# A change to a kernel

A Trainium2 kernel in Tile. Each change is traced through the code before it is run; then its result is given, and at the end why.

## The inputs

The reference program's inputs, by name, type and shape:

~~~text
L0_attn_x: float32 [4, 2048, 512]
L0_attn_mu_r: float32 [512]
L0_attn_mu_k: float32 [512]
L0_attn_mu_v: float32 [512]
L0_attn_wkv_w: float32 [512]
L0_attn_wkv_u: float32 [512]
L0_attn_Wr: float32 [512, 512]
L0_attn_Wk: float32 [512, 512]
L0_attn_Wv: float32 [512, 512]
L0_attn_Wo: float32 [512, 512]
L0_ffn_W1: float32 [2048, 512]
L0_ffn_W2: float32 [512, 2048]
L0_ffn_W3: float32 [2048, 512]
~~~

## The kernel

This version passes the check below. Parts that the changes do not touch are left out, as marked.

~~~python
from contextlib import ExitStack
import concourse.bass as bass
import concourse.tile as tile
from concourse import mybir
from concourse.bass import ds, ts
from concourse._compat import with_exitstack
F32 = mybir.dt.float32
AF = mybir.ActivationFunctionType
ALU = mybir.AluOpType
PSUM = bass.MemoryType.PSUM
DRAM = bass.MemoryType.DRAM
P = 128
H = 512
TB = 2 * H
TP = TB // P
OFF = 4
EPS = 1e-5
PP0 = -1e38
class InOrder:
    def __init__(self, tc, engine):
        self.tc, self.engine = tc, engine
    def __getattr__(self, op):
# ... lines 23 to 41 left out
):
    nc = tc.nc
    NT, C = x.shape
    F = 2 * w2.shape[1] * P
    NB = C // P
    KH = NB // 2
    NF = F // P
    NR = (NF + NB) // 2
    QR = NR // 2
    n_blocks = NT // TB
    per_batch = n_blocks // n_batch
    pe, dve, act, pool, sp = (InOrder(tc, e) for e in (nc.tensor, nc.vector, nc.scalar, nc.gpsimd, nc.sync))
    const = ctx.enter_context(tc.tile_pool(name="const", bufs=1))
    ring_a = ctx.enter_context(tc.tile_pool(name="ring_a", bufs=3))
    small = ctx.enter_context(tc.tile_pool(name="small", bufs=2))
    ps = ctx.enter_context(tc.tile_pool(name="ps", bufs=1, space=PSUM))
    dram = ctx.enter_context(tc.tile_pool(name="dram", bufs=1, space=DRAM))
    part_w = dram.tile([3 * KH + NF, P, 7, KH, P], F32, name="part_w")
    down_w = dram.tile([2, 7, KH, P, QR, P], F32, name="down_w")
    deep_w = dram.tile([5, 7, P, QR, P], F32, name="deep_w")
    stat_d = dram.tile([n_blocks, 2, TB], F32, name="stat_d")
    right = const.tile([P, 2, NR, TB], F32, name="right")
    xnT = const.tile([P, NB, OFF + TB], F32, name="xnT")
    tf = const.tile([P, 4, KH, H], F32, name="tf")
    k_sb, v_sb = (const.tile([P, NB, TB], F32, name=n) for n in ("k_sb", "v_sb"))
    pieces_w = const.tile([P, 8, QR, P], F32, name="pieces_w")
    sa, sb = (const.tile([P, OFF + TB], F32, name=n) for n in ("sa", "sb"))
    e1b, e1 = (const.tile([P, TB], F32, name=n) for n in ("e1b", "e1"))
    banks = [ps.tile([P, H], F32, name=f"bank{b}") for b in range(8)]
    turn = [0]
    NP = NF // 2
    def unit(j):
        return right[:, j // NP, j % NP, :]
    def r_of(h):
# ... lines 76 to 79 left out
        flat = pieces_w[:, 4 * (n % 2) : 4 * (n % 2) + 4].rearrange("p u q c -> p (u q c)")
# ... lines 81 to 85 left out
    def bank():
        turn[0] += 1
        return banks[(turn[0] - 1) % 8]
    x_tok = k_sb.rearrange("p b t -> p (b t)").rearrange("p (t c) -> p t c", c=C)
    spread = v_sb[:, 0:2, :]
    stage = [v_sb[:, 2 + s // 2, ts(s % 2, H)] for s in range(4)]
    u2_of = [e1b[:, ts(g, H)] for g in range(KH)]
    x22_of = [e1[:, ts(g, H)] for g in range(KH)]
    mix_of = {1: tf.rearrange("p f k t -> p (f k t)").rearrange("p (b t) -> p b t", t=TB)}
    mix_of[2], mix_of[0] = right[:, 0, 0:NB, :], right[:, 0, NB : 2 * NB, :]
    t4_of = {kind: unit(NP + n) for n, kind in enumerate((1, 2, 0))}
    vec = const.tile([P, 5, NB], F32, name="vec")
    omm = const.tile([P, 3, NB], F32, name="omm")
    weff = const.tile([P, NB], F32, name="weff")
    had_sb, eye_sb, ones = (const.tile([P, P], F32, name=n) for n in ("had_sb", "eye_sb", "ones"))
    neg_half = const.tile([P, TP], F32, name="neg_half")
    carry = const.tile([P, NB, 3], F32, name="carry")
    def load_tokens(i):
        sp.dma_start(out=x_tok, in_=x[ds(i * TB, TB), :].rearrange("(p t) c -> p t c", p=P))
    def load_channels(i, t0=0, n=TB):
        dst = xnT[:, :, OFF + t0 : OFF + t0 + n]
        sp.dma_start(out=dst, in_=xT[:, ds(i * TB + t0, n)].rearrange("(b p) t -> p b t", p=P))
    def token_statistics(key, tok):
        m = tok.shape[1]
        st = small.tile([P, TP, nc.vector.BN_STATS_DIM], F32, tag="st", name=f"st_{key}")
        mv = small.tile([P, TP, nc.vector.BN_AGGR_DIM], F32, tag="mv", name=f"mv_{key}")
        rs = small.tile([P, 2, TP], F32, tag="rs", name=f"rs_{key}")
        for t in range(m):
            dve.bn_stats(out=st[:, t, :], in_=tok[:, t, :])
        for t in range(m):
            dve.bn_aggr(out=mv[:, t, :], in_=st[:, t, :])
        dve.tensor_scalar(rs[:, 0, 0:m], mv[:, 0:m, 1], EPS, None, ALU.add)
        pool.tensor_tensor(rs[:, 0, 0:m], rs[:, 0, 0:m], neg_half[:, 0:m], ALU.pow)
        dve.scalar_tensor_tensor(rs[:, 1, 0:m], mv[:, 0:m, 0], -1.0, rs[:, 0, 0:m], ALU.mult, ALU.mult)
        return rs
    def statistics(i):
        rs = token_statistics(i, x_tok)
        sp.dma_start(out=stat_d[i].rearrange("s (p t) -> p s t", p=P), in_=rs)
        sp.dma_start(out=spread, in_=stat_d[i].unsqueeze(0).to_broadcast([P, 2, TB]))
    def token_before(i):
        if i % per_batch == 0:
            dve.memset(xnT[:, :, OFF - 1 : OFF], 0.0)
        else:
            dve.tensor_copy(xnT[:, :, OFF - 1 : OFF], xnT[:, :, OFF + TB - 1 : OFF + TB])
    def normalize():
        for b in range(NB):
            for s, op in ((0, ALU.mult), (1, ALU.add)):
                xb = xnT[:, b, OFF : OFF + TB]
                dve.tensor_tensor(xb, xb, spread[:, s, :], op)
                yield
    HT = H // P
    def load_first_tokens(t, m):
        src = x[ds(t * P, m * P), :].rearrange("(t p) c -> p t c", p=P)
        sp.dma_start(out=x_tok[:, t : t + m, :], in_=src)
    def first_statistics(half):
        return token_statistics(f"f{half}", x_tok[:, half * HT : (half + 1) * HT, :])
    def first_diagonals(half, rs):
        diag = v_sb[:, half, :].rearrange("p (s t q) -> p s t q", s=2, q=P)
        for t in range(HT):
            dve.tensor_scalar(diag[:, 0, t], eye_sb, rs[:, 0, t : t + 1], None, ALU.mult)
            act.activation(diag[:, 1, t], eye_sb, AF.Copy, scale=rs[:, 1, t : t + 1])
        return diag
    def first_spread(diag):
# ... lines 149 to 152 left out
        return pts
    def first_normalized(half, pts):
        for b in range(NB + 1):
            if b < NB:
# ... lines 157 to 160 left out
            if b:
                mix_here(1, b - 1, half * H, H)
    def mix_before(kind, b, t0=0, n=TB):
        m, before = mix_of[kind][:, b, t0 : t0 + n], xnT[:, b, OFF - 1 + t0 : OFF - 1 + t0 + n]
        act.activation(m, before, AF.Copy, scale=omm[:, kind, b : b + 1])
    def mix_here(kind, b, t0=0, n=TB):
        m, here = mix_of[kind][:, b, t0 : t0 + n], xnT[:, b, OFF + t0 : OFF + t0 + n]
        dve.scalar_tensor_tensor(m, here, vec[:, kind, b : b + 1], m, ALU.mult, ALU.add)
    def mixed_block(kind, b):
        mix_before(kind, b)
        mix_here(kind, b)
    def mixed(kind):
        for b in range(NB):
            mixed_block(kind, b)
    def load_square(i, kind):
        t = half_ring({1: 0, 2: 1, 0: 0}[kind], NB, C)
        sp.dma_start(out=t, in_=wrkv[kind])
        return t
    def projected(kind, w, h, half):
        pt = bank()
# ... lines 181 to 189 left out
    def wkv(h):
# ... lines 191 to 194 left out
        tt, stt, scan, copy = dve.tensor_tensor, dve.scalar_tensor_tensor, dve.tensor_tensor_scan, dve.tensor_copy
# ... lines 196 to 235 left out
        yield
    def quarters(m, first):
        return [m[:, kh * KH : (kh + 1) * KH, first + t * H : first + (t + 1) * H] for kh in range(2) for t in range(2)]
    def by_tile(t):
        return t.rearrange("p (k t) -> p k t", t=H)
    b11, b12, b21, b22 = quarters(xnT, OFF)
    t1, t2, t3, t4 = (tf[:, n] for n in range(4))
    def token_forms():
        sub = ALU.subtract
        pool.tensor_tensor(t1, b12, b11, sub)
        pool.tensor_tensor(t2, b22, t1, sub)
        pool.tensor_tensor(t3, b22, b12, sub)
        pool.tensor_tensor(t4, b21, t2, sub)
    def mix_forms(kind):
        m11, m12, m21, m22 = quarters(mix_of[kind], 0)
        if kind == 1:
            f1, f2 = (by_tile(s[:, OFF : OFF + TB]) for s in (sa, sb))
        else:
            slot = half_ring({2: 1, 0: 0}[kind], 2, KH, H)
            f1, f2 = slot[:, 0], slot[:, 1]
        f4 = by_tile(t4_of[kind])
        right_of[kind] = (m11, m21, m22, f1, f2, m12, f4)
        for out, x, y in ((f1, m12, m11), (f2, m22, f1), (m12, m22, m12), (f4, m21, f2)):
            dve.tensor_tensor(out, x, y, ALU.subtract)
            yield
    right_of = {"up": (b11, b21, b22, t1, t2, t3, t4)}
    def seven(key, w, right, tail, on11, on22, on12):
        m11, m21, m22, f1, f2, f3, f4 = right
        def product(pt, form, right, start):
            for b in range(KH):
                pe.matmul(
# ... lines 267 to 269 left out
        s5 = small.tile([P, H], F32, tag="s5", name=f"s5_{key}")
        pa, pf, pb, pc, pd = (bank() for _ in range(5))
# ... lines 272 to 289 left out
        sub = ALU.subtract
# ... lines 291 to 294 left out
    def forms_in(t):
        seven_forms([t[:, n] for n in range(3, 7)], *(t[:, n] for n in range(4)))
    def load_parts(i, n):
        t = ring_a.tile([P, 7, KH, P], F32, tag="a", name=f"part_{i}_{n}")
        if is_first(i, n):
            sp.dma_start(out=t[:, 0:4], in_=wpart[n])
            forms_in(t)
        else:
            sp.dma_start(out=t, in_=part_w[n])
        return t
# ... lines 305 to 309 left out
    def projected_pair(i, n, w, tail, hook):
        keep_parts(i, n, w)
        kind, g = (1, 2, 0)[n // KH], n % KH
        d11, d12, d21, d22 = (row_of(kind, mh * KH + g)[:, ts(t, H)] for mh in range(2) for t in range(2))
        def out(d, p):
            if kind == 0:
                act.activation(d, p, AF.Tanh, scale=0.5)
            else:
                act.copy(d, p)
        def on11(pa):
            out(d11, pa)
            hook()
        def on22(pa, pb, s5):
            dve.tensor_tensor(d22, pb, s5, ALU.add)
            hook()
        def on12(pc, s5):
            dve.tensor_tensor(d12, pc, s5, ALU.add)
            hook()
        pb, pc, pd = seven(f"{i}_r{n}", w, right_of[kind], tail, on11, on22, on12)
        left = [lambda: out(d21, pd)]
        if kind == 0:
            left += [lambda: out(d22, d22), lambda: out(d12, d12)]
        return left
    def up(i, j, w, tail, step):
        keep_parts(i, 3 * KH + j, w)
        h0, h1 = unit(j)[:, 0:H], unit(j)[:, H:TB]
        def on11(pa):
            act.activation(h0, pa, AF.Tanh, scale=0.5)
        def on22(pa, pb, s5):
            dve.scalar_tensor_tensor(h0, h0, 1.0, pa, ALU.add, ALU.mult)
            step()
            dve.tensor_tensor(pb, pb, s5, ALU.add)
        def on12(pc, s5):
            dve.tensor_tensor(pc, pc, s5, ALU.add)
            step()
        pb, pc, pd = seven(f"{i}_{j}", w, right_of["up"], tail, on11, on22, on12)
        return (
            lambda: act.activation(h1, pc, AF.Tanh, scale=0.5),
            lambda: dve.tensor_tensor(h0, h0, pd, ALU.mult),
            lambda: dve.scalar_tensor_tensor(h1, h1, 1.0, pc, ALU.add, ALU.mult),
            lambda: dve.tensor_tensor(h1, h1, pb, ALU.mult),
        )
# ... lines 352 to 355 left out
    def fold_products(n, m):
        left = []
        for part in (fold[a][:, ts(k, C)] for a in range(n, m) for k in range(2)):
            pt = bank()
            pe.matmul(pt, lhsT=had_sb, rhs=part, start=True, stop=True)
            left.append((part, pt))
        return left
    def fold_evict(left):
        for part, pt in left:
            act.mul(part, pt, 0.5 / float(F) ** 0.5)
    def fold_butterflies():
        at, spare = list(fold), e1
# ... lines 368 to 382 left out
        return sorted(enumerate(at), key=lambda p: p[1] is not e1)
    def down_parts(n):
        t = half_ring(n, 7, KH, P)
        if n >= NP:
            sp.dma_start(out=t[:, 0:4], in_=wo[n - NP])
        return t
    def down_forms(j, at, t):
        n, a = at[j] if j < NP else (j, None)
        def keep(form, src):
            far = down_w[n // QR, form : form + src.shape[1], :, :, n % QR, :]
            sp.dma_start(out=far.rearrange("f g p c -> p (f g) c"), in_=src.rearrange("p f g c -> p (f g) c"))
# ... lines 394 to 397 left out
        forms_in(t)
        return lambda: keep(0, t)
    PARTS = ((0, 0), (1, 0), (1, 1), (0, 1))
    DEEP = (1, 4, 6, 5, 2)
    def deep_forms(m):
        t = pieces_w[:, 0:7]
        for n, (rh, g) in enumerate(PARTS):
            sp.dma_start(out=t[:, n], in_=down_w[rh, DEEP[m], g])
        forms_in(t)
        return t
    def keep_deep(m, t):
        sp.dma_start(out=deep_w[m].rearrange("f p q c -> p f q c"), in_=t)
    def plain(form):
        return [("plain", form, PARTS[n]) for n in (0, 1, 3, 2)]
    def deep(m, *which):
        return [("deep", m, n) for n in which]
    order = (0, 1, 4, 6, 5, 3, 2)
    whole_program = [p for form in order for p in plain(form)]
    p1 = plain(0)
    program = [p1[0], p1[1], *deep(0, 0, 1), p1[2], *deep(0, 2), p1[3], *deep(0, 3, 4, 5), *deep(1, 0), *deep(0, 6)]
    for m, n in ((1, 1), (2, 0), (1, 2), (2, 1), (1, 3), (1, 4), (2, 2), (1, 5), (2, 3), (2, 4), (2, 5), (1, 6), (2, 6)):
        program += deep(m, n)
    for m, n in ((3, 0), (3, 1), (4, 0), (3, 2), (4, 1), (3, 3), (3, 4), (4, 2), (3, 5), (4, 3), (4, 4), (3, 6), (4, 5)):
        program += deep(m, n)
    p7 = plain(3)
    program += [p7[0], *deep(4, 6), *p7[1:]]
    DEEP_AT = (0, 4, 5, 6, 1, 3, 2)
    def piece(i, u):
        return pieces_w[:, (u + 4 - len(program if i else whole_program)) % 8]
    def load_piece(i, u):
        pieces = program if i else whole_program
        if u < len(pieces):
            kind, form, n = pieces[u]
            src = down_w[n[0], form, n[1]] if kind == "plain" else deep_w[form, DEEP_AT[n]]
            sp.dma_start(out=piece(i, u), in_=src)
    whole, lo, hi = slice(0, H), slice(0, H // 2), slice(H // 2, H)
    x11, x12, x22 = stage[0:2], stage[2:4], x22_of
    x21 = x11
    def quarter(kh, half, rh, cols):
        return right[:, kh, rh * QR : (rh + 1) * QR, ds(half * H + cols.start, cols.stop - cols.start)]
    def parts_of(kh, half):
        return [quarter(kh, half, rh, cols) for rh in range(2) for cols in (lo, hi)]
    def difference(out, x0, x1):
        dve.tensor_tensor(out, x0, x1, ALU.subtract)
    def differences(out, x0, x1):
        for o, p0, p1 in zip(out, x0, x1):
            difference(o, p0, p1)
    def add(slot, pt, cols=whole):
        dve.tensor_tensor(slot[:, cols], pt[:, cols], slot[:, cols], ALU.add)
    class Down:
        def __init__(self, i):
            self.i, self.u = i, 0
        def at(self, mh, g, half):
            return ts(mh * KH + g, P), ds(self.i * TB + half * H, H)
        def residual(self, slots, mh, half):
            for g in range(KH):
                c, t = self.at(mh, g, half)
                sp.dma_start(out=slots[g], in_=xT[c, t])
        def store(self, slot, mh, g, half, cols=whole):
            c, t = self.at(mh, g, half)
            sp.dma_start(out=outT[c, t][:, cols], in_=slot[:, cols])
        def product(self, what, pt, rows, cols, start=False):
            assert what == (program if self.i else whole_program)[self.u]
            load_piece(self.i, self.u + 7)
            self.u += 1
            self.matmuls(pt, self.u - 1, rows, cols, start)
        def matmuls(self, pt, u, rows, cols, start=False):
            w = piece(self.i, u)
            for n in range(QR):
# ... lines 467 to 469 left out
                )
        def plain_step(self, form, g, rh, pts, y, start=False):
            self.product(("plain", form, (rh, g)), pts[g], quarter(*y, rh, whole), whole, start and rh == 0)
        def plain_product(self, form, pts, y, then, start=False):
            for g in range(KH):
                for rh in range(2):
                    self.plain_step(form, g, rh, pts, y, start)
                then(g)
    def down_whole(i, advance, next_parts):
        d = Down(i)
        y11, y12, y21, y22 = (parts_of(kh, half) for kh in range(2) for half in range(2))
        pa, pb, pc = ([bank() for _ in range(KH)] for _ in range(3))
        s5 = [small.tile([P, H], F32, tag="s5", name=f"s5_{i}_d{g}") for g in range(KH)]
        d.residual(x11, 0, 0)
        d.plain_product(0, pa, (0, 0), lambda g: act.copy(pb[g], pa[g]), True)
        differences(y11, y12, y11)
        advance(1)
        next_parts()
        def c11(g):
            add(x11[g], pa[g])
            d.store(x11[g], 0, g, 0)
        d.plain_product(1, pa, (1, 0), c11)
        d.residual(x12, 0, 1)
        d.residual(x22, 1, 1)
        advance(8)
        d.plain_product(4, pc, (0, 0), lambda g: act.copy(s5[g], pc[g]), True)
        differences(y12, y22, y12)
        for g in range(KH):
            add(x22[g], s5[g])
        advance(4)
        d.plain_product(6, pc, (1, 1), lambda g: None)
        differences(y22, y22, y11)
        d.plain_product(5, pb, (1, 1), lambda g: act.copy(u2_of[g], pb[g]))
        differences(y21, y21, y22)
        for g in range(KH):
            add(x12[g], pc[g])
            add(x12[g], u2_of[g])
            d.store(x12[g], 0, g, 1)
        d.residual(x21, 1, 0)
        advance(3)
        def c22(g):
            add(x22[g], pb[g])
            d.store(x22[g], 1, g, 1)
        d.plain_product(3, pb, (0, 1), c22)
        advance(7)
        def c21(g):
            add(x21[g], pb[g])
            d.store(x21[g], 1, g, 0)
        d.plain_product(2, pb, (1, 0), c21)
    class Deep:
        def __init__(self, down, m, banks_of, rights, slots):
            self.m = m
            self.down, (self.a, self.b, self.f), self.q, self.t = down, banks_of, rights, slots
            self.s5 = small.tile([P, H // 2], F32, tag="s5", name=f"s5_{down.i}_d{m}")
        def clear(self):
            for pt in (self.a, self.f):
                act.activation(pt[:, lo], had_sb.unsqueeze(1).to_broadcast([P, 2, P]), AF.Copy, scale=0.0)
        def forms(self, *which):
            q11, q12, q21, q22 = self.q
            t1, t2, t3, t4 = self.t
            for n in which:
                difference(*((t1, q12, q11), (t2, q22, t1), (t3, q22, q12), (t4, q21, t2))[n])
        def step(self, *which):
            q11, q12, q21, q22 = self.q
            t1, t2, t3, t4 = self.t
            a, b, f = self.a, self.b, self.f
            for n in which:
                pt, rows, cols = (
                    (a, q11, lo), (f, t1, lo), (b, t2, hi), (a, q22, hi), (a, q21, lo), (b, t3, hi), (b, t4, lo),
                )[n]
                self.down.product(("deep", self.m, n), pt, rows, cols)
                if n == 0:
                    act.copy(b[:, hi], a[:, lo])
                elif n == 1:
                    act.copy(self.s5, f[:, lo])
                elif n == 2:
                    act.copy(a[:, hi], b[:, hi])
                elif n == 5:
                    act.copy(b[:, lo], b[:, hi])
        def onto(self, slots, *which):
            for g in which:
                add(slots[g], (self.a, self.b)[g])
                dve.tensor_tensor(slots[g][:, hi], slots[g][:, hi], self.s5, ALU.add)
    def down(i, advance, next_parts, last):
        d = Down(i)
        y11, y12, y21, y22 = (parts_of(kh, half) for kh in range(2) for half in range(2))
        pa = [bank() for _ in range(KH)]
        sets = [[bank() for _ in range(3)] for _ in range(2)]
        free = [s.rearrange("p f k c -> p (f k c)")[:, 0 : QR * (H // 2)].rearrange("p (q t) -> p q t", q=QR) for s in (
            ring_a.tile([P, 7, KH, P], F32, tag="a", name=f"right_{i}_{n}") for n in range(3))]
        k_flat, tf_flat = k_sb.rearrange("p b t -> p (b t)"), tf.rearrange("p f k t -> p (f k t)")
        in_k, in_tf = (
            [flat[:, ds(n * QR * H // 2, QR * H // 2)].rearrange("p (q t) -> p q t", q=QR) for n in range(3)]
            for flat in (k_flat, tf_flat)
        )
        d0 = Deep(d, 0, sets[0], y21, [*free, in_tf[0]])
        d1 = Deep(d, 1, sets[1], y11, [*in_k, in_tf[1]])
        d2 = Deep(d, 2, sets[0], y22, [*free, in_tf[2]])
        d3 = Deep(d, 3, sets[1], y22, [*in_k, y22[2]])
        d4 = Deep(d, 4, sets[0], y21, [*free, y21[2]])
        def forms(out, x0, x1, n):
            difference(out[n], x0[n], x1[n])
        def first(g, rh):
            d.plain_step(0, g, rh, pa, (0, 0), True)
        d.residual(x11, 0, 0)
        d.residual(x12, 0, 1)
        d.residual(x22, 1, 1)
        d0.clear()
        d0.forms(0, 1, 2, 3)
        first(0, 0)
        first(0, 1)
        d1.clear()
        add(x11[0], pa[0])
        advance(1)
        d0.step(0, 1)
        first(1, 0)
        for n in (0, 1):
            forms(y11, y12, y11, n)
        d1.forms(0)
        d0.step(2)
        for n in (0, 1):
            forms(y12, y22, y12, n)
        first(1, 1)
        add(x11[1], pa[1])
        for g in range(KH):
            act.copy(u2_of[g], pa[g])
        for n in (2, 3):
            forms(y11, y12, y11, n)
        d1.forms(1)
        d0.step(3, 4)
        d0.onto(x11, 0)
        d1.forms(2, 3)
        d0.step(5)
        d1.step(0)
        d0.step(6)
        for n in (2, 3):
            forms(y12, y22, y12, n)
        d2.forms(0)
        d0.onto(x11, 1)
        d2.clear()
        d2.forms(1)
        d1.step(1)
        d2.step(0)
        d2.forms(2, 3)
        d1.step(2)
        d2.step(1)
        d1.step(3, 4)
        for n in (0, 1):
            forms(y22, y22, y11, n)
        for g in range(KH):
            d.store(x11[g], 0, g, 0)
        d1.onto(x12, 0)
        d1.onto(x22, 0)
        d2.step(2)
        d3.forms(0)
        d1.step(5)
        advance(2)
        d2.step(3)
        forms(y22, y22, y11, 3)
        d2.step(4)
        forms(y22, y22, y11, 2)
        d2.onto(x12, 0)
        d.residual(x21, 1, 0)
        d2.step(5)
        d3.clear()
        for n in (0, 1):
            forms(y21, y21, y22, n)
        d1.step(6)
        d1.onto(x12, 1)
        d1.onto(x22, 1)
        d2.step(6)
        d2.onto(x12, 1)
        d3.step(0)
        d4.clear()
        d3.step(1)
        d3.forms(1)
        d4.forms(0)
        d4.step(0)
        for n in (3, 2):
            forms(y21, y21, y22, n)
        d3.step(2)
        d4.forms(1)
        d4.step(1)
        d3.forms(2)
        d3.step(3)
        advance(2)
        d3.step(4)
        d3.forms(3)
        d4.step(2)
        d4.forms(2)
        d3.onto(u2_of, 0)
        act.copy(pa[0], u2_of[0])
        d3.step(5)
        def c12(g):
            add(x12[g], u2_of[g])
            d.store(x12[g], 0, g, 1)
        c12(0)
        d4.step(3)
        advance(2)
        d4.step(4)
        d4.forms(3)
        d3.step(6)
        d3.onto(u2_of, 1)
        act.copy(pa[1], u2_of[1])
        c12(1)
        d4.step(5)
        d4.onto(x21, 0)
        d.plain_step(3, 0, 0, pa, (0, 1))
        advance(2)
        d4.step(6)
        d4.onto(x21, 1)
        next_parts()
        advance(7)
        def ends(pt, g, cols=whole):
            for slots, half in ((x22, 1), (x21, 0)):
                add(slots[g], pt, cols)
                d.store(slots[g], 1, g, half, cols)
        d.plain_step(3, 0, 1, pa, (0, 1))
        ends(pa[0], 0)
        if not last:
            for rh in range(2):
                d.plain_step(3, 1, rh, pa, (0, 1))
            ends(pa[1], 1)
            return
        other = sets[0][2]
        act.copy(other[:, hi], pa[1][:, hi])
        for pt, cols in ((pa[1], lo), (other, hi)):
            for rh in range(2):
                d.matmuls(pt, d.u + rh, quarter(0, 1, rh, cols), cols)
            ends(pt, 1, cols)
    pool.memset(neg_half, -0.5)
    pool.memset(ones, 1.0)
    load_first_tokens(0, 2)
    load_first_tokens(2, 2)
    sp.dma_start(out=had_sb, in_=had)
    sp.dma_start(out=eye_sb, in_=eye)
    sp.dma_start(out=vec, in_=vecs.rearrange("p (v c) -> p v c", v=5))
# ... lines 707 to 721 left out
    first_normalized(0, spread_0)
    fold_evict(left)
    diag_1 = first_diagonals(1, first_statistics(1))
    pending = {}
    for i in range(n_blocks):
        last = i + 1 == n_blocks
        if i % per_batch == 0:
            dve.memset(carry[:, :, 0:1], PP0)
            dve.memset(carry[:, :, 1:3], 0.0)
        pieces = (None for h in range(NB) for _ in wkv(h))
        def step():
            next(pieces, None)
        tail = ()
        if i == 0:
            for kind, after in ((1, 2), (2, 0), (0, None)):
                w = w_next
                if after is not None:
                    w_next = load_square(i, after)
                    if kind != 1:
                        mixed(after)
                if kind == 2:
                    token_forms()
                for n in range(2 * NB):
                    if kind == 1:
                        if n == NB - 1:
# ... lines 747 to 755 left out
                    if kind == 2 and n == 2:
                        fold_evict(fold_products(5, NP))
                        folded = fold_butterflies()
            parts = [load_parts(i, 3 * KH + n) for n in range(2)]
        else:
            def mix_chores(*kinds):
                for kind in kinds:
                    mix_before(kind, 0)
                    for b in range(NB):
                        if b + 1 < NB:
                            mix_before(kind, b + 1)
                        mix_here(kind, b)
                        yield
                    yield from mix_forms(kind)
            for kind in (1, 2) if i == 1 else (1,):
                next(pending[kind])
            chores, hooks = mix_chores(0) if i == 1 else mix_chores(2, 0), [0]
            for n in range(3 * KH):
                parts.append(load_parts(i, n + 2))
                if n == KH:
                    token_forms()
                def hook():
                    hooks[0] += 1
                    for _ in range(1 if i == 1 or hooks[0] % 3 else 2):
                        next(chores, None)
                    if hooks[0] in (9, 11, 12, 14, 15, 17, 18):
                        step()
                tail = projected_pair(i, n, parts.pop(0), tail, hook)
        for j in range(NF):
            if j + 2 < NF:
                parts.append(load_parts(i, 3 * KH + j + 2))
            if i == 0 and j <= NR:
                if j > 1:
                    keep_down()
# ... lines 790 to 792 left out
                    if j == 0:
                        keep_down()
                    t_next = down_parts(j + 1) if j + 1 < NR else None
            if i == 1 and j in (3, 5, 7, 9, 11):
                keep_deep(j // 2 - 1, t)
            if i == 1 and j in (1, 3, 5, 7, 9):
                t = deep_forms(j // 2)
            if j == NF - 1:
                for u in range(7):
                    load_piece(i, u)
            tail = up(i, j, parts.pop(0), tail, step)
        for f in tail:
            f()
        for _ in pieces:
            pass
        def next_tokens():
            token_before(i + 1)
            load_channels(i + 1)
            statistics(i + 1)
            yield
            yield from normalize()
            for kind in (1, 2) if i == 0 else (1,):
                for b in range(NB):
                    mixed_block(kind, b)
                    yield
                pending[kind] = mix_forms(kind)
                for _ in range(3):
                    next(pending[kind])
                    yield
        chores = iter(()) if last else next_tokens()
        def advance(n):
            for _ in range(n):
                next(chores, None)
        def next_parts():
            if not last:
                parts.extend(load_parts(i + 1, n) for n in range(2))
        if not last:
            load_tokens(i + 1)
        if i == 0:
            down_whole(i, advance, next_parts)
        else:
            down(i, advance, next_parts, last)
def kernel(**inputs):
    import numpy as np
    import concourse.bacc as bacc
# ... lines 838 to 840 left out
    B, T, C = x.shape
# ... lines 842 to 846 left out
    F, KH = a["ffn_W1"].shape[0], C // P // 2
    def square(w):
        return w.T.reshape(C // P, P, C).transpose(1, 0, 2)
    def parts(w_t):
        return w_t.reshape(2, KH, P, -1)
    w1, w3 = (parts(a["ffn_" + n].T).reshape(2, KH, P, F // P, P) for n in ("W1", "W3"))
# ... lines 853 to 871 left out
    args = {
        n: nc.dram_tensor(n, v.shape, mybir.dt.from_np(v.dtype), kind="ExternalInput").ap() for n, v in arrays.items()
    }
    out = nc.dram_tensor("out", (C, B * T), F32, kind="ExternalOutput").ap()
# ... lines 876 to 880 left out
~~~

## The check

Each version is built for the chip and then run in the instruction-level simulator with its race detector on. The run must end, and the outputs must be finite and agree with the reference within bounds. A version can fail by a data race, a semaphore race, a deadlock, NaN or inf, wrong values, a read of memory that it has not written, or a refusal by the build. The simulator fills memory that was never written with NaN and refuses most reads of bytes that still belong to an earlier tile. Tile gives a tile its slot at its first write; tiles of one tag take their slots in the order in which the code first writes them, while other ready work may be reordered; a deadlock over slots is found when the kernel is built.

## Change 1, to the kernel above

~~~diff
--- before.py
+++ after.py
@@ -1,4 +1,5 @@
 from contextlib import ExitStack
+from itertools import chain
 import concourse.bass as bass
 import concourse.tile as tile
 from concourse import mybir
@@ -58,7 +59,7 @@
     dram = ctx.enter_context(tc.tile_pool(name="dram", bufs=1, space=DRAM))
     part_w = dram.tile([3 * KH + NF, P, 7, KH, P], F32, name="part_w")
     down_w = dram.tile([2, 7, KH, P, QR, P], F32, name="down_w")
-    deep_w = dram.tile([5, 7, P, QR, P], F32, name="deep_w")
+    deep_w = dram.tile([6, 7, P, QR, P], F32, name="deep_w")
     stat_d = dram.tile([n_blocks, 2, TB], F32, name="stat_d")
     right = const.tile([P, 2, NR, TB], F32, name="right")
     xnT = const.tile([P, NB, OFF + TB], F32, name="xnT")
@@ -86,14 +87,16 @@
     def bank():
         turn[0] += 1
         return banks[(turn[0] - 1) % 8]
-    x_tok = k_sb.rearrange("p b t -> p (b t)").rearrange("p (t c) -> p t c", c=C)
+    k_flat, v_flat = (t.rearrange("p b t -> p (b t)") for t in (k_sb, v_sb))
+    tf_flat = tf.rearrange("p f k t -> p (f k t)")
+    x_first, x_tok = (flat.rearrange("p (t c) -> p t c", c=C) for flat in (k_flat, tf_flat))
     spread = v_sb[:, 0:2, :]
     stage = [v_sb[:, 2 + s // 2, ts(s % 2, H)] for s in range(4)]
     u2_of = [e1b[:, ts(g, H)] for g in range(KH)]
     x22_of = [e1[:, ts(g, H)] for g in range(KH)]
-    mix_of = {1: tf.rearrange("p f k t -> p (f k t)").rearrange("p (b t) -> p b t", t=TB)}
-    mix_of[2], mix_of[0] = right[:, 0, 0:NB, :], right[:, 0, NB : 2 * NB, :]
-    t4_of = {kind: unit(NP + n) for n, kind in enumerate((1, 2, 0))}
+    mix_of = {1: tf_flat.rearrange("p (b t) -> p b t", t=TB), 2: right[:, 0, 0:NB, :], 0: right[:, 0, NB : 2 * NB, :]}
+    mix_later = {1: right[:, 1, 0:NB, :], 2: right[:, 0, NB : 2 * NB, :], 0: right[:, 1, NB : 2 * NB, :]}
+    t4_of = {kind: unit(1 + n) for n, kind in enumerate((1, 2, 0))}
     vec = const.tile([P, 5, NB], F32, name="vec")
     omm = const.tile([P, 3, NB], F32, name="omm")
     weff = const.tile([P, NB], F32, name="weff")
@@ -119,9 +122,25 @@
         dve.scalar_tensor_tensor(rs[:, 1, 0:m], mv[:, 0:m, 0], -1.0, rs[:, 0, 0:m], ALU.mult, ALU.mult)
         return rs
     def statistics(i):
-        rs = token_statistics(i, x_tok)
+        sums = small.tile([P, 2, TP], F32, tag="sums", name=f"sums_{i}")
+        rs = small.tile([P, 2, TP], F32, tag="rs", name=f"rs_{i}")
+        mean = small.tile([P, TP], F32, tag="mean", name=f"mean_{i}")
+        for t in range(TP):
+            tok = x_tok[:, t, :]
+            act.activation(tok, tok, AF.Copy, accum_out=sums[:, 0, t : t + 1])
+            yield
+        pool.tensor_scalar(mean, sums[:, 0, :], -1.0 / C, None, ALU.mult)
+        for t in range(TP):
+            tok = x_tok[:, t, :]
+            act.activation(tok, tok, AF.Square, bias=mean[:, t : t + 1], accum_out=sums[:, 1, t : t + 1])
+            if t + 1 < TP:
+                yield
+        pool.tensor_scalar(rs[:, 0, :], sums[:, 1, :], 1.0 / C, EPS, ALU.mult, ALU.add)
+        pool.tensor_tensor(rs[:, 0, :], rs[:, 0, :], neg_half, ALU.pow)
+        pool.tensor_tensor(rs[:, 1, :], mean, rs[:, 0, :], ALU.mult)
         sp.dma_start(out=stat_d[i].rearrange("s (p t) -> p s t", p=P), in_=rs)
         sp.dma_start(out=spread, in_=stat_d[i].unsqueeze(0).to_broadcast([P, 2, TB]))
+        yield
     def token_before(i):
         if i % per_batch == 0:
             dve.memset(xnT[:, :, OFF - 1 : OFF], 0.0)
@@ -136,9 +155,9 @@
     HT = H // P
     def load_first_tokens(t, m):
         src = x[ds(t * P, m * P), :].rearrange("(t p) c -> p t c", p=P)
-        sp.dma_start(out=x_tok[:, t : t + m, :], in_=src)
+        sp.dma_start(out=x_first[:, t : t + m, :], in_=src)
     def first_statistics(half):
-        return token_statistics(f"f{half}", x_tok[:, half * HT : (half + 1) * HT, :])
+        return token_statistics(f"f{half}", x_first[:, half * HT : (half + 1) * HT, :])
     def first_diagonals(half, rs):
         diag = v_sb[:, half, :].rearrange("p (s t q) -> p s t q", s=2, q=P)
         for t in range(HT):
@@ -240,12 +259,10 @@
         return t.rearrange("p (k t) -> p k t", t=H)
     b11, b12, b21, b22 = quarters(xnT, OFF)
     t1, t2, t3, t4 = (tf[:, n] for n in range(4))
-    def token_forms():
-        sub = ALU.subtract
-        pool.tensor_tensor(t1, b12, b11, sub)
-        pool.tensor_tensor(t2, b22, t1, sub)
-        pool.tensor_tensor(t3, b22, b12, sub)
-        pool.tensor_tensor(t4, b21, t2, sub)
+    def token_forms(eng):
+        for out, x, y in ((t1, b12, b11), (t2, b22, t1), (t3, b22, b12), (t4, b21, t2)):
+            eng.tensor_tensor(out, x, y, ALU.subtract)
+            yield
     def mix_forms(kind):
         m11, m12, m21, m22 = quarters(mix_of[kind], 0)
         if kind == 1:
@@ -398,7 +415,7 @@
         forms_in(t)
         return lambda: keep(0, t)
     PARTS = ((0, 0), (1, 0), (1, 1), (0, 1))
-    DEEP = (1, 4, 6, 5, 2)
+    DEEP = (1, 4, 6, 5, 2, 3)
     def deep_forms(m):
         t = pieces_w[:, 0:7]
         for n, (rh, g) in enumerate(PARTS):
@@ -415,12 +432,12 @@
     whole_program = [p for form in order for p in plain(form)]
     p1 = plain(0)
     program = [p1[0], p1[1], *deep(0, 0, 1), p1[2], *deep(0, 2), p1[3], *deep(0, 3, 4, 5), *deep(1, 0), *deep(0, 6)]
-    for m, n in ((1, 1), (2, 0), (1, 2), (2, 1), (1, 3), (1, 4), (2, 2), (1, 5), (2, 3), (2, 4), (2, 5), (1, 6), (2, 6)):
-        program += deep(m, n)
-    for m, n in ((3, 0), (3, 1), (4, 0), (3, 2), (4, 1), (3, 3), (3, 4), (4, 2), (3, 5), (4, 3), (4, 4), (3, 6), (4, 5)):
-        program += deep(m, n)
-    p7 = plain(3)
-    program += [p7[0], *deep(4, 6), *p7[1:]]
+    for m, *which in (
+        (1, 1), (5, 0), (1, 2), (5, 4), (2, 0), (1, 3, 4), (5, 1), (2, 1), (5, 2), (1, 5), (2, 2), (5, 3), (1, 6),
+        (2, 3, 4), (5, 5), (2, 5), (5, 6), (3, 0), (2, 6), (3, 1), (4, 0), (3, 2), (4, 1), (3, 3, 4), (4, 4, 2), (3, 5),
+        (4, 5), (3, 6), (4, 3, 6),
+    ):
+        program += deep(m, *which)
     DEEP_AT = (0, 4, 5, 6, 1, 3, 2)
     def piece(i, u):
         return pieces_w[:, (u + 4 - len(program if i else whole_program)) % 8]
@@ -475,7 +492,7 @@
                 for rh in range(2):
                     self.plain_step(form, g, rh, pts, y, start)
                 then(g)
-    def down_whole(i, advance, next_parts):
+    def down_whole(i, chores, next_parts):
         d = Down(i)
         y11, y12, y21, y22 = (parts_of(kh, half) for kh in range(2) for half in range(2))
         pa, pb, pc = ([bank() for _ in range(KH)] for _ in range(3))
@@ -483,20 +500,20 @@
         d.residual(x11, 0, 0)
         d.plain_product(0, pa, (0, 0), lambda g: act.copy(pb[g], pa[g]), True)
         differences(y11, y12, y11)
-        advance(1)
+        chores.start()
         next_parts()
+        chores.statistics(2 * TP)
         def c11(g):
             add(x11[g], pa[g])
             d.store(x11[g], 0, g, 0)
         d.plain_product(1, pa, (1, 0), c11)
         d.residual(x12, 0, 1)
         d.residual(x22, 1, 1)
-        advance(8)
         d.plain_product(4, pc, (0, 0), lambda g: act.copy(s5[g], pc[g]), True)
         differences(y12, y22, y12)
         for g in range(KH):
             add(x22[g], s5[g])
-        advance(4)
+        chores.tokens(6)
         d.plain_product(6, pc, (1, 1), lambda g: None)
         differences(y22, y22, y11)
         d.plain_product(5, pb, (1, 1), lambda g: act.copy(u2_of[g], pb[g]))
@@ -506,23 +523,23 @@
             add(x12[g], u2_of[g])
             d.store(x12[g], 0, g, 1)
         d.residual(x21, 1, 0)
-        advance(3)
+        chores.tokens(2)
         def c22(g):
             add(x22[g], pb[g])
             d.store(x22[g], 1, g, 1)
         d.plain_product(3, pb, (0, 1), c22)
-        advance(7)
+        chores.tokens(4)
+        chores.mix()
         def c21(g):
             add(x21[g], pb[g])
             d.store(x21[g], 1, g, 0)
         d.plain_product(2, pb, (1, 0), c21)
     class Deep:
-        def __init__(self, down, m, banks_of, rights, slots):
+        def __init__(self, down, m, banks_of, rights, slots, s5):
             self.m = m
-            self.down, (self.a, self.b, self.f), self.q, self.t = down, banks_of, rights, slots
-            self.s5 = small.tile([P, H // 2], F32, tag="s5", name=f"s5_{down.i}_d{m}")
-        def clear(self):
-            for pt in (self.a, self.f):
+            self.down, (self.a, self.b, self.f), self.q, self.t, self.s5 = down, banks_of, rights, slots, s5
+        def clear(self, which=("a", "f")):
+            for pt in (getattr(self, n) for n in which):
                 act.activation(pt[:, lo], had_sb.unsqueeze(1).to_broadcast([P, 2, P]), AF.Copy, scale=0.0)
         def forms(self, *which):
             q11, q12, q21, q22 = self.q
@@ -546,31 +563,49 @@
                     act.copy(a[:, hi], b[:, hi])
                 elif n == 5:
                     act.copy(b[:, lo], b[:, hi])
-        def onto(self, slots, *which):
-            for g in which:
-                add(slots[g], (self.a, self.b)[g])
-                dve.tensor_tensor(slots[g][:, hi], slots[g][:, hi], self.s5, ALU.add)
-    def down(i, advance, next_parts, last):
+        def onto(self, g, *slots, cols=(whole,)):
+            for slot in slots:
+                for c in cols:
+                    add(slot[g], (self.a, self.b)[g], c)
+                    if c != lo:
+                        dve.tensor_tensor(slot[g][:, hi], slot[g][:, hi], self.s5, ALU.add)
+    def down(i, chores, next_parts, last):
         d = Down(i)
         y11, y12, y21, y22 = (parts_of(kh, half) for kh in range(2) for half in range(2))
         pa = [bank() for _ in range(KH)]
         sets = [[bank() for _ in range(3)] for _ in range(2)]
-        free = [s.rearrange("p f k c -> p (f k c)")[:, 0 : QR * (H // 2)].rearrange("p (q t) -> p q t", q=QR) for s in (
-            ring_a.tile([P, 7, KH, P], F32, tag="a", name=f"right_{i}_{n}") for n in range(3))]
-        k_flat, tf_flat = k_sb.rearrange("p b t -> p (b t)"), tf.rearrange("p f k t -> p (f k t)")
-        in_k, in_tf = (
-            [flat[:, ds(n * QR * H // 2, QR * H // 2)].rearrange("p (q t) -> p q t", q=QR) for n in range(3)]
-            for flat in (k_flat, tf_flat)
-        )
-        d0 = Deep(d, 0, sets[0], y21, [*free, in_tf[0]])
-        d1 = Deep(d, 1, sets[1], y11, [*in_k, in_tf[1]])
-        d2 = Deep(d, 2, sets[0], y22, [*free, in_tf[2]])
-        d3 = Deep(d, 3, sets[1], y22, [*in_k, y22[2]])
-        d4 = Deep(d, 4, sets[0], y21, [*free, y21[2]])
-        def forms(out, x0, x1, n):
-            difference(out[n], x0[n], x1[n])
+        def slot(flat, n=0):
+            return flat[:, ds(n * QR * H // 2, QR * H // 2)].rearrange("p (q t) -> p q t", q=QR)
+        free = [
+            slot(ring_a.tile([P, 7, KH, P], F32, tag="a", name=f"right_{i}_{n}").rearrange("p f k c -> p (f k c)"))
+            for n in range(3)
+        ]
+        in_k, in_tf = ([slot(flat, n) for n in range(3)] for flat in (k_flat, tf_flat))
+        s5 = [small.tile([P, H], F32, tag="s5", name=f"s5_{i}_d{n}")[:, cols] for n in range(2) for cols in (lo, hi)]
+        d0 = Deep(d, 0, sets[0], y21, [*free, in_k[2]], s5[0])
+        d1 = Deep(d, 1, sets[1], y11, [slot(v_flat), *in_k[0:2], in_tf[0]], s5[2])
+        d2 = Deep(d, 2, sets[0], y22, [*free, in_tf[1]], s5[1])
+        d5 = Deep(d, 5, (*pa, sets[1][2]), y12, [y12[0], in_tf[2], y12[1], y12[2]], s5[3])
+        d3 = Deep(d, 3, sets[1], y22, [*in_k, y22[2]], s5[0])
+        d4 = Deep(d, 4, sets[0], y21, [*free, y21[2]], s5[1])
+        def sums(out, x0, x1, *which):
+            for n in which:
+                difference(out[n], x0[n], x1[n])
+        def t1(*which):
+            sums(y11, y12, y11, *which)
+        def t2(*which):
+            sums(y22, y22, y11, *which)
+        def t3(*which):
+            sums(y12, y22, y12, *which)
+        def t4(*which):
+            sums(y21, y21, y22, *which)
         def first(g, rh):
             d.plain_step(0, g, rh, pa, (0, 0), True)
+        def with_u2(g):
+            for slots, mh, half in ((x12, 0, 1), (x22, 1, 1), (x21, 1, 0)):
+                add(slots[g], u2_of[g])
+                if slots is not x21:
+                    d.store(slots[g], mh, g, half)
         d.residual(x11, 0, 0)
         d.residual(x12, 0, 1)
         d.residual(x22, 1, 1)
@@ -579,124 +614,121 @@
         first(0, 0)
         first(0, 1)
         d1.clear()
+        chores.start()
         add(x11[0], pa[0])
-        advance(1)
         d0.step(0, 1)
         first(1, 0)
-        for n in (0, 1):
-            forms(y11, y12, y11, n)
+        chores.statistics(4)
+        t1(0, 1)
         d1.forms(0)
         d0.step(2)
-        for n in (0, 1):
-            forms(y12, y22, y12, n)
+        chores.statistics(2)
+        t3(0, 1)
         first(1, 1)
+        chores.statistics(4)
         add(x11[1], pa[1])
         for g in range(KH):
             act.copy(u2_of[g], pa[g])
-        for n in (2, 3):
-            forms(y11, y12, y11, n)
+        t1(2, 3)
         d1.forms(1)
-        d0.step(3, 4)
-        d0.onto(x11, 0)
+        d0.step(3)
+        chores.statistics(1)
+        d0.step(4)
+        chores.statistics(2)
+        d0.onto(0, x11)
         d1.forms(2, 3)
         d0.step(5)
+        chores.statistics(1)
         d1.step(0)
         d0.step(6)
-        for n in (2, 3):
-            forms(y12, y22, y12, n)
-        d2.forms(0)
-        d0.onto(x11, 1)
+        chores.statistics(2)
+        t3(2, 3)
+        d0.onto(1, x11)
+        d5.clear("a")
         d2.clear()
-        d2.forms(1)
+        d2.forms(0, 1)
         d1.step(1)
-        d2.step(0)
-        d2.forms(2, 3)
+        d5.step(0)
+        d5.forms(0)
         d1.step(2)
-        d2.step(1)
-        d1.step(3, 4)
-        for n in (0, 1):
-            forms(y22, y22, y11, n)
         for g in range(KH):
             d.store(x11[g], 0, g, 0)
-        d1.onto(x12, 0)
-        d1.onto(x22, 0)
+        d5.step(4)
+        d5.forms(1)
+        d2.forms(2, 3)
+        d2.step(0)
+        d5.forms(2)
+        d1.step(3)
+        d5.forms(3)
+        d1.step(4)
+        d.residual(x21, 1, 0)
+        d5.clear("f")
+        d1.onto(0, x12, x22)
+        d5.step(1)
+        t2(0, 1)
+        d2.step(1)
+        chores.tokens(3)
+        d5.step(2)
+        d1.step(5)
         d2.step(2)
+        chores.tokens(2)
+        d5.step(3)
+        d5.onto(0, x22, x21)
+        d1.step(6)
+        d1.onto(1, x12, x22)
+        d2.step(3)
+        t2(3)
+        d2.step(4)
+        t2(2)
+        d2.onto(0, x12)
         d3.forms(0)
-        d1.step(5)
-        advance(2)
-        d2.step(3)
-        forms(y22, y22, y11, 3)
-        d2.step(4)
-        forms(y22, y22, y11, 2)
-        d2.onto(x12, 0)
-        d.residual(x21, 1, 0)
+        d5.step(5)
         d2.step(5)
+        t4(0, 1)
+        d5.step(6)
+        d5.onto(1, x22, x21)
         d3.clear()
-        for n in (0, 1):
-            forms(y21, y21, y22, n)
-        d1.step(6)
-        d1.onto(x12, 1)
-        d1.onto(x22, 1)
+        d3.forms(1)
+        d3.step(0)
         d2.step(6)
-        d2.onto(x12, 1)
-        d3.step(0)
+        d2.onto(1, x12)
         d4.clear()
+        d4.forms(0)
         d3.step(1)
-        d3.forms(1)
-        d4.forms(0)
         d4.step(0)
-        for n in (3, 2):
-            forms(y21, y21, y22, n)
+        t4(3, 2)
         d3.step(2)
         d4.forms(1)
         d4.step(1)
         d3.forms(2)
         d3.step(3)
-        advance(2)
+        d4.forms(2)
+        chores.tokens(2)
         d3.step(4)
         d3.forms(3)
-        d4.step(2)
-        d4.forms(2)
-        d3.onto(u2_of, 0)
-        act.copy(pa[0], u2_of[0])
-        d3.step(5)
-        def c12(g):
-            add(x12[g], u2_of[g])
-            d.store(x12[g], 0, g, 1)
-        c12(0)
-        d4.step(3)
-        advance(2)
         d4.step(4)
         d4.forms(3)
+        d4.step(2)
+        d3.onto(0, u2_of)
+        with_u2(0)
+        d3.step(5)
+        next_parts()
+        chores.tokens(5)
+        d4.step(5)
+        chores.mix()
         d3.step(6)
-        d3.onto(u2_of, 1)
-        act.copy(pa[1], u2_of[1])
-        c12(1)
-        d4.step(5)
-        d4.onto(x21, 0)
-        d.plain_step(3, 0, 0, pa, (0, 1))
-        advance(2)
+        d3.onto(1, u2_of)
+        with_u2(1)
+        d4.step(3)
+        d4.onto(0, x21)
+        d.store(x21[0], 1, 0, 0)
+        if last:
+            d4.onto(1, x21, cols=(hi,))
+            d.store(x21[1], 1, 1, 0, hi)
         d4.step(6)
-        d4.onto(x21, 1)
-        next_parts()
-        advance(7)
-        def ends(pt, g, cols=whole):
-            for slots, half in ((x22, 1), (x21, 0)):
-                add(slots[g], pt, cols)
-                d.store(slots[g], 1, g, half, cols)
-        d.plain_step(3, 0, 1, pa, (0, 1))
-        ends(pa[0], 0)
-        if not last:
-            for rh in range(2):
-                d.plain_step(3, 1, rh, pa, (0, 1))
-            ends(pa[1], 1)
-            return
-        other = sets[0][2]
-        act.copy(other[:, hi], pa[1][:, hi])
-        for pt, cols in ((pa[1], lo), (other, hi)):
-            for rh in range(2):
-                d.matmuls(pt, d.u + rh, quarter(0, 1, rh, cols), cols)
-            ends(pt, 1, cols)
+        left_over = lo if last else whole
+        d4.onto(1, x21, cols=(left_over,))
+        d.store(x21[1], 1, 1, 0, left_over)
     pool.memset(neg_half, -0.5)
     pool.memset(ones, 1.0)
     load_first_tokens(0, 2)
@@ -722,7 +754,29 @@
     first_normalized(0, spread_0)
     fold_evict(left)
     diag_1 = first_diagonals(1, first_statistics(1))
-    pending = {}
+    def order_of(i):
+        rkv, (first, *rest) = range(3 * KH), range(3 * KH, 3 * KH + NF)
+        return [first, *rest] if i == 0 else [first, *rkv, *rest]
+    class Chores:
+        def __init__(self, i):
+            self.i = i
+            self.of_statistics, self.of_tokens = statistics(i), chain(normalize(), token_forms(dve))
+        def start(self):
+            if self.i < n_blocks:
+                token_before(self.i)
+                load_channels(self.i)
+        def do(self, pieces, n):
+            if self.i < n_blocks:
+                for _ in range(n):
+                    next(pieces)
+        def statistics(self, n):
+            self.do(self.of_statistics, n)
+        def tokens(self, n):
+            self.do(self.of_tokens, n)
+        def mix(self):
+            mix_of.update(mix_later)
+            for b in range(NB if self.i < n_blocks else 0):
+                mix_before(1, b)
     for i in range(n_blocks):
         last = i + 1 == n_blocks
         if i % per_batch == 0:
@@ -731,6 +785,11 @@
         pieces = (None for h in range(NB) for _ in wkv(h))
         def step():
             next(pieces, None)
+        def group(n):
+            order = order_of(i)
+            if n + 2 < len(order):
+                parts.append(load_parts(i, order[n + 2]))
+            return parts.pop(0)
         tail = ()
         if i == 0:
             for kind, after in ((1, 2), (2, 0), (0, None)):
@@ -740,7 +799,8 @@
                     if kind != 1:
                         mixed(after)
                 if kind == 2:
-                    token_forms()
+                    for _ in token_forms(pool):
+                        pass
                 for n in range(2 * NB):
                     if kind == 1:
                         if n == NB - 1:
@@ -756,7 +816,7 @@
                     if kind == 2 and n == 2:
                         fold_evict(fold_products(5, NP))
                         folded = fold_butterflies()
-            parts = [load_parts(i, 3 * KH + n) for n in range(2)]
+            parts = [load_parts(i, n) for n in order_of(i)[:2]]
         else:
             def mix_chores(*kinds):
                 for kind in kinds:
@@ -767,23 +827,23 @@
                         mix_here(kind, b)
                         yield
                     yield from mix_forms(kind)
-            for kind in (1, 2) if i == 1 else (1,):
-                next(pending[kind])
-            chores, hooks = mix_chores(0) if i == 1 else mix_chores(2, 0), [0]
+            for b in range(NB):
+                mix_here(1, b)
+            k_forms = mix_forms(1)
+            tail = up(i, 0, group(0), tail, lambda: next(k_forms))
+            for _ in k_forms:
+                pass
+            chores, hooks = mix_chores(2, 0), [0]
             for n in range(3 * KH):
-                parts.append(load_parts(i, n + 2))
-                if n == KH:
-                    token_forms()
                 def hook():
                     hooks[0] += 1
-                    for _ in range(1 if i == 1 or hooks[0] % 3 else 2):
+                    for _ in range(1 if hooks[0] % 3 else 2):
                         next(chores, None)
-                    if hooks[0] in (9, 11, 12, 14, 15, 17, 18):
+                    if hooks[0] in (5, 6, 8, 11, 12, 13, 14, 15, 17):
                         step()
-                tail = projected_pair(i, n, parts.pop(0), tail, hook)
-        for j in range(NF):
-            if j + 2 < NF:
-                parts.append(load_parts(i, 3 * KH + j + 2))
+                tail = projected_pair(i, n, group(1 + n), tail, hook)
+        for j in range(0 if i == 0 else 1, NF):
+            w = group(j if i == 0 else 3 * KH + j)
             if i == 0 and j <= NR:
                 if j > 1:
                     keep_down()
@@ -793,45 +853,27 @@
                     if j == 0:
                         keep_down()
                     t_next = down_parts(j + 1) if j + 1 < NR else None
-            if i == 1 and j in (3, 5, 7, 9, 11):
+            if i == 1 and j in (3, 5, 7, 9, 11, 13):
                 keep_deep(j // 2 - 1, t)
-            if i == 1 and j in (1, 3, 5, 7, 9):
+            if i == 1 and j in (1, 3, 5, 7, 9, 11):
                 t = deep_forms(j // 2)
             if j == NF - 1:
                 for u in range(7):
                     load_piece(i, u)
-            tail = up(i, j, parts.pop(0), tail, step)
+            tail = up(i, j, w, tail, step)
         for f in tail:
             f()
         for _ in pieces:
             pass
-        def next_tokens():
-            token_before(i + 1)
-            load_channels(i + 1)
-            statistics(i + 1)
-            yield
-            yield from normalize()
-            for kind in (1, 2) if i == 0 else (1,):
-                for b in range(NB):
-                    mixed_block(kind, b)
-                    yield
-                pending[kind] = mix_forms(kind)
-                for _ in range(3):
-                    next(pending[kind])
-                    yield
-        chores = iter(()) if last else next_tokens()
-        def advance(n):
-            for _ in range(n):
-                next(chores, None)
         def next_parts():
             if not last:
-                parts.extend(load_parts(i + 1, n) for n in range(2))
+                parts.extend(load_parts(i + 1, n) for n in order_of(i + 1)[:2])
         if not last:
             load_tokens(i + 1)
         if i == 0:
-            down_whole(i, advance, next_parts)
+            down_whole(i, Chores(i + 1), next_parts)
         else:
-            down(i, advance, next_parts, last)
+            down(i, Chores(i + 1), next_parts, last)
 def kernel(**inputs):
     import numpy as np
     import concourse.bacc as bacc
~~~

### Trace

1. The hunks, in diff order.
   - `chain` is imported and `deep_w` grows from 5 to 6 forms in DRAM.
   - `x_tok` moves from `k_sb` to `tf`, with `x_first` left in `k_sb`. `mix_later` is new, and `t4_of` moves to units 1 to 3.
   - `statistics` becomes a generator on ScalarE and GpSimd, with tags `sums` and `mean`.
   - `token_forms` takes an engine and yields.
   - `DEEP` gains form 3 and `program` is rewritten with a sixth deep product.
   - `down_whole` gets a `chores` object.
   - `Deep` takes its `s5`; `clear` and `onto` change.
   - `down` gets `slot(v_flat)`, `d5`, halves of two `s5` tiles and a new order.
   - `order_of`, `Chores` and `group` are added. `up(i, 0)` precedes the projections, hook numbers change, and `keep_deep` also runs at j=13.

2. Sizes. `stage` reaches `v_sb[:, 3]` and `u2_of` cuts `e1b` (1024) into KH pieces, so NB=4, KH=2, C=512. Three slots of QR*256 must fit `k_flat` (4096), so QR<=5. j=13 must exist, which fits NF=16, NR=10, QR=5, NP=8. One slot is then 1280 elements.

3. Does SBUF still fit? Bytes per partition, small tiles padded to 32:
   - right 81920, xnT 16448, tf 16384, k and v 32768, pieces_w 20480 make 168000.
   - sa and sb 8224, e1 and e1b 8192, three squares 1536, vec/omm/weff 192, neg_half and carry 96 bring 186240.
   - ring_a at 3*7168=21504 gives 207744.
   - small, two buffers each: s5 4096, st about 384, mv 128, rs 128 give 212480.
   - `sums` (128) and `mean` (64) bring about 212,700, against about 208 KiB.

   The printed tiles fit, with little left. Tiles in the omitted lines are not known, so a small risk of refusal remains.

4. Are the new operands legal? `activation` with `accum_out` on SBUF and a `[P,1]` bias is within what ScalarE takes. The GpSimd operations in `statistics` touch only SBUF tiles. `mean` holds minus the mean, so Square with that bias sums the squared deviations. rs[1] is minus mean times the inverse root, the same value as before. Nothing is wrong here.

5. Does `program` match the calls, as `product` asserts? After (0,6), the list has (1,1),(5,0),(1,2),(5,4),(2,0),(1,3),(1,4),(5,1),(2,1),(5,2),(1,5),(2,2),(5,3),(1,6),(2,3),(2,4),(5,5),(2,5),(5,6),(3,0),(2,6). `down` calls them in that order. The end, (3,3),(3,4),(4,4),(4,2),(3,5),(4,5),(3,6),(4,3),(4,6), also agrees. No assertion fires.

6. Does `d5` damage banks in use? Its a and b are `pa`, first copied by `act.copy(u2_of[g], pa[g])` and added to x11. Its f is `sets[1][2]`, shared with d1. `d5.clear("f")` follows `d1.step(1)`, which copied f into `s5[2]`. Its slot `y12[0]` is written by `d5.forms(0)` after `d5.step(0)` read q11, and `y12[2]` by `d5.forms(3)` after `d5.step(4)` read q21. These uses are ordered.

7. Can the ring slots deadlock? `free` takes three `a` slots. `next_parts()` first writes two more after `d4.step(1)` and `d4.step(2)`, the last reads of free[0] and free[1]. The third load comes in `group(0)`, after `d4.step(5)` read free[2]. No cycle appears. The two `s5` tiles are first written by `d0.step(1)` and `d1.step(1)`, two buffers for two tiles.

8. How many trips does `statistics` make? Calls 1 to 8 run the Copy for t=0..7. Call 9 runs `mean` and the Square for t=0. Call 15 runs t=6. Call 16 runs t=7, skips `if t + 1 < TP: yield`, and goes on through the powers to both DMAs, the second being `sp.dma_start(out=spread, ...)`, before the final `yield`. `down_whole` asks for `2 * TP` = 16. `down` asks 4+2+4+1+2+1+2 = 16, so no StopIteration arises.

9. Does d1 overwrite tokens still being summed? Its t4 is `in_tf[0]`, tf elements 0..1279, tokens 0, 1 and half of 2. `d1.forms(2, 3)` follows call 13, whose Square was t=4. Those tokens are finished. `in_tf[1]` and `in_tf[2]` are written only after call 16. This placement holds.

10. What shares the v slot? d1 is built with `[slot(v_flat), *in_k[0:2], in_tf[0]]`, so its t1 is v_flat elements 0..1279: all of `v_sb[:, 0]` and 256 of `v_sb[:, 1]`. `spread = v_sb[:, 0:2, :]` is elements 0..2047 and covers the whole slot. `d1.forms(0)` writes t1 after call 4, and `d1.forms(1)` reads it after call 10. The remaining reader is step 1, entry `(f, t1, lo)`.

11. Is `d1.step(1)` ahead of call 16? The code has `d0.step(6)`, then `chores.statistics(2)` (calls 15 and 16, the spread DMA), then `t3(2, 3)`, `d0.onto(1, x11)`, `d5.clear("a")`, `d2.clear()`, `d2.forms(0, 1)`, and only then `d1.step(1)`. Between the DMA and that product nothing rewrites the slot. The DMA is therefore ordered after the `d1.forms(1)` read, and the matmul is ordered after the DMA. Every access has an order, so it is not a race, but the matmul takes inverse deviations and scaled means in place of t1.

12. Is a block affected? `Chores.do` skips when `self.i < n_blocks` is false, so the last block is clean, and block 0 uses `down_whole`, where no deep form lives in v. Any block with 1 <= i < n_blocks-1 is hit. The old `mix_chores(0) if i == 1 else mix_chores(2, 0)` and the `if not last` end of the old `down` point to three or more blocks. `NT` itself is not printed.

13. How far does it spread? f is copied to `s5[2]`, and `d1.onto` adds it to the hi columns of x12 and x22 for both g, which are stored. The spread values are finite, an inverse deviation being of order one, so the error is finite and large. No NaN arises, since `spread` is fully written.

14. Remaining places. `chores.mix()` writes `right[:, 1, 0:4]` ahead of `d4.step(3)` and `d4.step(6)`, which read rh=1 rows 5 to 9 of kh=1. `d3.step(6)` reads `y22[2]`, also rows 5 to 9. Tokens calls total 3+2+2+5=12, equal to 8 normalize plus 4 forms. The earlier hooks 5 and 6 start `wkv` while kind 1 may still read `sa`/`sb`. `wkv` and `seven` are partly left out, so this is not judged.

15. Weighing: the build and the order assertions look sound, and the space margin is thin but positive. The one fault met on every schedule is the spread DMA landing over d1's t1 before its product. The expected failure is finite output off in the second half of the middle blocks' token columns. The doubts are whether n_blocks exceeds 2 and what the omitted lines do.

Verdict before the run: it gives wrong values (chance of passing: 6 in 100).

### Result

The version deadlocked.

~~~text
DeadlockException: Deadlock detected!
Tile s5_1_d1_2266 (needed by I-2477, InstTensorCopy from kernel.py::26) is waiting for a slot of tag 's5' of pool 'small' (bufs=2); all of that tag's slots are held by s5_1_d0_2263, s5_1_d1_2265.
If the tiles on a line above must be live at the same time, raise bufs= for their tag or give some of them another tag.
  line 918, in kernel: with tile.TileContext(nc) as tc:
~~~

## Trying a fix

The message has `s5_1_d1_2266` waiting while `s5_1_d0_2263` and `s5_1_d1_2265` hold both `s5` slots. Step 7's two tiles are really four: `small.tile` stands inside the loop over `cols`. Thus `s5[3]`, needed by the copy in `d5.step(1)`, waits for `s5[0]`, kept for d3, and `s5[2]`, kept until `d1.onto(1, x12, x22)` after `d1.step(6)`, which TensorE reaches later. The repair must allocate per `n` and slice afterwards; more buffers cost space. Two reuses ahead of a last read also need mending. Steps 10 and 11 found the spread DMA over d1's t1, so call 16 must follow `d1.step(1)`. In `down_whole`, `chores.mix()` overwrites `right[:, 1, 0:4]` before `d.plain_product(2, pb, (1, 0), c21)` reads those rows; it must follow.

~~~diff
--- before.py
+++ after.py
@@ -530,9 +530,9 @@
         d.plain_product(3, pb, (0, 1), c22)
         chores.tokens(4)
-        chores.mix()
         def c21(g):
             add(x21[g], pb[g])
             d.store(x21[g], 1, g, 0)
         d.plain_product(2, pb, (1, 0), c21)
+        chores.mix()
     class Deep:
         def __init__(self, down, m, banks_of, rights, slots, s5):
@@ -582,5 +582,6 @@
         ]
         in_k, in_tf = ([slot(flat, n) for n in range(3)] for flat in (k_flat, tf_flat))
-        s5 = [small.tile([P, H], F32, tag="s5", name=f"s5_{i}_d{n}")[:, cols] for n in range(2) for cols in (lo, hi)]
+        s5_tiles = [small.tile([P, H], F32, tag="s5", name=f"s5_{i}_d{n}") for n in range(2)]
+        s5 = [t[:, cols] for t in s5_tiles for cols in (lo, hi)]
         d0 = Deep(d, 0, sets[0], y21, [*free, in_k[2]], s5[0])
         d1 = Deep(d, 1, sets[1], y11, [slot(v_flat), *in_k[0:2], in_tf[0]], s5[2])
@@ -642,5 +643,5 @@
         d1.step(0)
         d0.step(6)
-        chores.statistics(2)
+        chores.statistics(1)
         t3(2, 3)
         d0.onto(1, x11)
@@ -649,4 +650,5 @@
         d2.forms(0, 1)
         d1.step(1)
+        chores.statistics(1)
         d5.step(0)
         d5.forms(0)
~~~

Two tiles now fill two slots, and each half is reused only after its last `onto`. Statistics still makes 16 calls, the last before `d5.forms(1)` writes over token 7 in `in_tf[2]`. In `down_whole` the mix comes after all reads of `right`. Space does not grow. The remaining risk is the earlier `wkv` hooks against `sa` and `sb`, whose lines are left out; a pass is more likely than not. Chance of passing: 70 in 100.

The patched version passed the check.

The run confirms that the patched version builds and passes; it was not run on a chip. Two tiles cut into halves cure the deadlock with no more order than needed. The two moves also preserve t1 and the rh=0 rows, though no run tested either hunk alone. Given up are the early issue of the sixteenth statistics call and of block 1's `mix_before` beside the last product of `down_whole`.

## Why change 1 failed

Each evaluation of `tile()` on an SBUF pool such as `small` makes a separate tile that, once written, needs its own slot from its first write to its last use, whatever its name; the code and the message show this. Before the change each `Deep` made one `s5` tile, and `d2.step(1)`, the third first write, followed `d0.onto(x11, 1)`, the last read of the first.

For the other two faults, tracked order does not keep a value: bytes must not be rewritten, in program order, before the last read that needs their old value.

On a chip. The build stops while the instructions are being ordered, so no program exists and nothing reaches a chip.

The trace in hindsight. Step 7 went wrong: "The two `s5` tiles are first written by `d0.step(1)` and `d1.step(1)`, two buffers for two tiles." It took the two names for two tiles. Listing first writes and last reads of `s5[0]` to `s5[3]` would have shown a third slot needed at `d5.step(1)`, before `d1.onto(1, x12, x22)`. Step 1's "halves of two `s5` tiles" carries the same error, and step 15's claim that the build looks sound rests on it.

The second fault, in steps 10 to 13, stands on the code, but its effect was not run: the deadlock stopped the build first. The patched version does not have it.

The trace also missed a third fault, in block 0, so step 15's "The one fault met on every schedule" is false. Step 14 checks `chores.mix()` against `down` only, not against the last product of `down_whole`. Its effect was not run either, and the patched version removes it by placing the call after that product.

To carry over. When a change builds tiles inside a nested comprehension, count the evaluations of the `tile` call rather than the distinct names. Then set each tile's first write and last read against `bufs` of its tag.
